# A change to a kernel

A Trainium2 kernel in raw Bass for eight cores. Each change is traced through the code before it is run; then its result is given, and at the end why.

## The inputs

From the reference program:

~~~python
kernel_name = 'mk_macaron_d1_jaxref_1024_1fdd2e'
~~~

The reference program's inputs, by name, type and shape, before any split over the cores:

~~~text
L0_attn_x: float32 [8, 2048, 1024]
L0_attn_Wq: float32 [1024, 1024]
L0_attn_Wk: float32 [1024, 1024]
L0_attn_Wv: float32 [1024, 1024]
L0_attn_Wo: float32 [1024, 1024]
L0_attn_Wg1: float32 [1024, 64]
L0_attn_Wg2: float32 [64, 1024]
L0_attn_gamma: float32 [1024]
L0_attn_beta: float32 [1024]
L0_ffn_w_gate: float32 [2816, 1024]
L0_ffn_w_up: float32 [2816, 1024]
L0_ffn_w_down: float32 [1024, 2816]
~~~

## The kernel

This version passes the check below.

~~~python
import numpy as np
import ml_dtypes
from contextlib import ExitStack
import concourse.bass as bass
import concourse.mybir as mybir
from concourse.bass_utils import run_bass_kernel_spmd
F32 = mybir.dt.float32
BF16 = mybir.dt.bfloat16
I32 = mybir.dt.int32
I16 = mybir.dt.int16
AF = mybir.ActivationFunctionType
ALU = mybir.AluOpType
AX = mybir.AxisListType
NTOK, DM, TILE = 2048, 1024, 128
NT = NTOK // TILE
DK = DM // TILE
FFI = 2816
NKI = FFI // TILE
H, HD = 16, 64
CH = [(0, 512), (512, 512), (1024, 512), (1536, 512), (2048, 512), (2560, 256)]
HP = {"A": (0, 1536), "B": (1536, 1280)}
NG = 8
GTOK = 256
P_64 = float(2.0 ** 64)
P_M64 = float(2.0 ** -64)
HSC = float(np.float32(1.0) / np.float32(12.0)) * 2.0 ** 63
HMIN = 0.5e-12 * 2.0 ** 63
M16 = float(2.0 ** -16)
KEEP = int(-64)
EPS = 1e-5
WPIECES = ([("g", r, 0, DM) for r in range(NKI)] + [("u", r, 0, DM) for r in range(NKI)]
           + [("d", r, c, w) for r in range(DK) for c, w in ((0, 1024), (1024, 1024), (2048, 768))])
class Idle:
    def __getattr__(self, name):
        return lambda *a, **k: Idle()
class Signals:
    def __init__(self, nc, es):
        self.nc, self.es = nc, es
        self.h, self.n, self.value = {}, {}, {}
        self.counting = True
    def sem(self, name):
        if name not in self.h:
            self.h[name] = self.es.enter_context(self.nc.semaphore(name))
            self.n[name] = 0
        return self.h[name]
    def done(self, instr, name, *key, by=1):
        instr.then_inc(self.sem(name), by)
        self.n[name] += by
        self.value[(name,) + key] = name, self.n[name]
        return instr
    def landed(self, instr, name, *key):
        return self.done(instr, name, *key, by=16)
    def same(self, old, new):
        self.value[new] = self.value[old]
    def at(self, name, *key):
        if self.counting:
            return None, 1
        sem, n = self.value[(name,) + key]
        return self.h[sem], n
    def start_over(self):
        self.counting = False
        self.n = {k: 0 for k in self.n}
def build_program():
    nc = bass.Bass("TRN2", target_bir_lowering=False)
    dx = nc.dram_tensor("x", [NTOK, DM], F32, kind="ExternalInput").ap()
    dw = {n: nc.dram_tensor("w" + n, [DM, DM], F32, kind="ExternalInput").ap()
          for n in ("q", "k", "v", "o")}
    dwg1 = nc.dram_tensor("wg1", [128, DK * HD], F32, kind="ExternalInput").ap()
    dwg2 = nc.dram_tensor("wg2", [HD, DM], F32, kind="ExternalInput").ap()
    dgb = nc.dram_tensor("d_gb", [128, 2 * DK], F32, kind="ExternalInput").ap()
    dwf = {"g": nc.dram_tensor("wgate", [FFI, DM], F32, kind="ExternalInput").ap(),
           "u": nc.dram_tensor("wup", [FFI, DM], F32, kind="ExternalInput").ap(),
           "d": nc.dram_tensor("wdown", [DM, FFI], F32, kind="ExternalInput").ap()}
    dcos = nc.dram_tensor("d_cosr", [128, NTOK], BF16, kind="ExternalInput").ap()
    dsin = nc.dram_tensor("d_sinr", [128, NTOK], BF16, kind="ExternalInput").ap()
    dp128 = nc.dram_tensor("d_p128t", [128, 128], BF16, kind="ExternalInput").ap()
    dident = nc.dram_tensor("d_ident", [128, 128], BF16, kind="ExternalInput").ap()
    dmask = nc.dram_tensor("d_mask4", [128, 512], BF16, kind="ExternalInput").ap()
    dbmask = nc.dram_tensor("d_bmask", [128, 128], BF16, kind="ExternalInput").ap()
    dout = nc.dram_tensor("out", [NTOK, DM], F32, kind="ExternalOutput").ap()
    s_x1 = nc.dram_tensor("s_x1", [NTOK, DM], F32).ap()
    s_x2 = nc.dram_tensor("s_x2", [NTOK, DM], F32).ap()
    s_w = {n: nc.dram_tensor("s_w" + n, [128, NKI * DM], BF16).ap() for n in ("g", "u", "d")}
    s_a = {n: nc.dram_tensor("s_a" + n, [DM, DM], BF16).ap() for n in ("q", "k", "v", "o")}
    es = ExitStack()
    S = Signals(nc, es)
    done, landed, at = S.done, S.landed, S.at
    rows = lambda t: slice(t * TILE, (t + 1) * TILE)
    wb = lambda ap: ap.rearrange("p (b w) -> p b w", w=16)
    def over16(ap, nb):
        return ap[:, 0:nb].unsqueeze(2).broadcast_to([128, nb, 16])
    def sb(stack):
        return lambda n, c, d, p=128: stack.enter_context(nc.sbuf_tensor(n, [p, c], d))
    B = sb(es)
    ident = B("ident", 128, BF16)
    p128t = B("p128t", 128, BF16)
    mask4 = B("mask4", 512, BF16)
    cosr = B("cosr", NTOK, BF16)
    sinr = B("sinr", NTOK, BF16)
    wg1 = B("wg1b", DK * HD, BF16)
    wg2 = B("wg2b", DM, BF16)
    gb = B("gb", 2 * DK, F32)
    bmask = B("bmask", 128, BF16)
    half = B("half", 1, F32)
    mhalf = B("mhalf", 1, F32)
    def ffn_tensors(f, order):
        st = ExitStack()
        A = sb(st)
        z = {}
        for n in order:
            z["W" + n] = A(f"W{n}{f}", NKI * DM, BF16)
        z["xin"] = [A(f"xin{f}_{i}", DM, F32) for i in range(4)]
        z["xn"] = A(f"xn{f}", DM, F32)
        z["cx"] = A(f"cx{f}", DM, I16)
        z["xq"] = A(f"xq{f}", DM, BF16)
        z["xqT"] = [A(f"xqT{f}_{i}", DM, BF16) for i in range(2)]
        z["st6"] = A(f"st6{f}", 12, F32)
        z["mv"] = A(f"mv{f}", 2, F32)
        z["rs"] = [A(f"rs{f}_{i}", 4, F32) for i in range(2)]
        for p, nb in (("x", 64), ("h", 96)):
            z["bm" + p] = A(f"bm{p}{f}", nb, F32)
            z["sh" + p] = A(f"sh{p}{f}", nb, F32)
            z["iv" + p] = A(f"iv{p}{f}", nb, F32)
        tail = ExitStack()
        T = sb(tail)
        z["h"] = {p: T(f"h{p}{f}", HP[p][1], F32) for p in "AB"}
        z["hq"] = {p: T(f"hq{p}{f}", HP[p][1], BF16) for p in "AB"}
        z["hqT"] = T(f"hqT{f}", FFI, BF16)
        z["ch"] = T(f"ch{f}", 1536, I16)
        z["sg"] = [T(f"sg{f}_{i}", 512, F32) for i in range(2)]
        tail.close()
        return st, z
    stack, Z0 = ffn_tensors(0, "gud")
    wst = ExitStack()
    A = sb(wst)
    wl = [A(f"wl{i}", DM, F32) for i in range(3)]
    wc = [A(f"wc{i}", DM, I16) for i in range(2)]
    wq = [A(f"wq{i}", DM, BF16) for i in range(2)]
    wbm = A("wbm", 64, F32)
    wsh = [A(f"wsh{i}", 64, F32) for i in range(2)]
    wiv = A("wiv", 64, F32)
    wst.close()
    stack.close()
    ast = ExitStack()
    A = sb(ast)
    aw = {"q": A("awq", 8192, BF16), "k": A("awk", 8192, BF16)}
    vt = [[A(f"vt{i}_{j}", DM, BF16) for j in range(2)] for i in range(2)]
    ktm = [A(f"ktm{j}", DM, BF16) for j in range(2)]
    aw["v"] = A("awv", 8192, BF16)
    aw["o"] = A("awo", 8192, BF16)
    xl = [A(f"xl{i}", DM, F32) for i in range(3)]
    A("Wg_ahead", NKI * DM, BF16)
    xr = [A(f"xr{i}", DM, F32) for i in range(2)]
    xb = [A(f"xb{i}", DM, BF16) for i in range(2)]
    xnT = A("xnT", DK * GTOK, BF16)
    qs = [A(f"qs{i}", 512, BF16) for i in range(2)]
    qc = [A(f"qc{i}", 512, BF16) for i in range(2)]
    qr = [A(f"qr{i}", 512, BF16) for i in range(2)]
    qkf = {n: [A(f"{n}f{i}", DK * GTOK, BF16) for i in range(2)] for n in "qk"}
    g1 = [A(f"g1_{i}", GTOK, BF16) for i in range(2)]
    th = A("th", DM, F32)
    sTm = [A(f"sTm{i}", 512, BF16) for i in range(4)]
    S32 = A("S32", 512, F32)
    Sb = [A(f"Sb{i}", DM, BF16) for i in range(2)]
    og = A("og", DM, F32)
    yb = A("yb", DM, BF16)
    yT = A("yT", DM, BF16)
    a6 = A("a6", 12, F32)
    amv = A("amv", 2, F32)
    ars = [A(f"ars{i}", 4, F32) for i in range(3)]
    o6 = A("o6", 12, F32)
    omv = A("omv", 2, F32)
    ors = [A(f"ors{i}", 4, F32) for i in range(2)]
    ast.close()
    stack, Z1 = ffn_tensors(1, "udg")
    stack.close()
    ZF = [Z0, Z1]
    XSRC, XDST = [dx, s_x2], [s_x1, dout]
    pst = ExitStack()
    PS = lambda n, c, d: pst.enter_context(nc.psum_tensor(n, [128, c], d))
    psg = [PS(f"psg{i}", 512, F32) for i in range(2)]
    psu = [PS(f"psu{i}", 512, F32) for i in range(2)]
    psd = PS("psd", 1024, F32)
    psT = [PS(f"psT{i}", 1024, BF16) for i in range(2)]
    pst.close()
    psP = [PS(f"psP{i}", 512, F32) for i in range(2)]
    psR = PS("psR", 512, F32)
    psC = [PS(f"psC{i}", 512, F32) for i in range(2)]
    psO = PS("psO", 1024, F32)
    psY = PS("psY", 1024, BF16)
    pst.close()
    def sync_program(y):
        for name, dst, src in (("ident", ident, dident), ("p128t", p128t, dp128),
                               ("mask4", mask4, dmask), ("cosr", cosr, dcos),
                               ("sinr", sinr, dsin), ("gb", gb, dgb),
                               ("bmask", bmask, dbmask)):
            landed(y.dma_start(out=dst[:], in_=src), "ld_" + name)
        for i, (n, r, c, w) in enumerate(WPIECES):
            if i >= 3:
                y.wait_ge(*at("w_rounded", i - 3))
            landed(y.dma_start(out=wl[i % 3][:, 0:w], in_=dwf[n][rows(r), c:c + w]),
                   f"ld_wl{i % 3}", i)
            if i == 40:
                for t in range(3):
                    landed(y.dma_start(out=Z0["xin"][t][:], in_=dx[rows(t), :]),
                           f"ld_xin0_{t}", t)
        for n in "gud":
            y.wait_ge(*at("w_resident", [i for i, p in enumerate(WPIECES) if p[0] == n][-1]))
            landed(y.dma_start(out=s_w[n], in_=Z0["W" + n][:]), "st_w", n)
        ffn_traffic(y, 0)
        attention_traffic(y)
        ffn_traffic(y, 1)
        for i in range(4):
            y.wait_ge(*at(f"st_x1_{i}", NT - 4 + i))
    def ffn_traffic(y, f):
        xin = ZF[f]["xin"]
        for t in range(NT):
            if t + 3 < NT:
                if t >= 1:
                    y.wait_ge(*at(f"st_x{f}_{(t - 1) % 4}", t - 1))
                landed(y.dma_start(out=xin[(t + 3) % 4][:], in_=XSRC[f][rows(t + 3), :]),
                       f"ld_xin{f}_{(t + 3) % 4}", t + 3)
            y.wait_ge(*at(f"x_added{f}", t))
            landed(y.dma_start(out=XDST[f][rows(t), :], in_=xin[t % 4][:]),
                   f"st_x{f}_{t % 4}", t)
    def attention_traffic(y):
        for t in range(NT - 4, NT):
            y.wait_ge(*at(f"st_x0_{t % 4}", t))
        for t in range(3):
            landed(y.dma_start(out=xl[t][:], in_=s_x1[rows(t), :]), f"ld_xl{t % 3}", t)
        for n in "qkvo":
            y.wait_ge(*at("st_a" + n))
            landed(y.dma_start(out=aw[n][:].rearrange("p (k c) -> p k c", c=DM),
                               in_=s_a[n].rearrange("(k p) c -> p k c", p=128)), "ld_a" + n)
        y.wait_ge(*at("st_w", "d"))
        landed(y.dma_start(out=Z1["Wg"][:], in_=s_w["g"]), "ld_Wg1")
        for c in range(NT):
            if c + 3 < NT:
                y.wait_ge(*at("x_normed", c))
                landed(y.dma_start(out=xl[c % 3][:], in_=s_x1[rows(c + 3), :]),
                       f"ld_xl{c % 3}", c + 3)
            if c >= 2:
                y.wait_ge(*at("att_added", c - 2))
                landed(y.dma_start(out=s_x2[rows(c - 2), :], in_=xr[c % 2][:]),
                       f"st_xr{c % 2}", c - 2)
                y.wait_ge(*at(f"st_xr{c % 2}", c - 2))
            landed(y.dma_start(out=xr[c % 2][:], in_=s_x1[rows(c), :]), f"ld_xr{c % 2}", c)
        for c in (NT - 2, NT - 1):
            y.wait_ge(*at("att_added", c))
            landed(y.dma_start(out=s_x2[rows(c), :], in_=xr[c % 2][:]), f"st_xr{c % 2}", c)
        y.wait_ge(*at("intra", NT - 1, 1))
        landed(y.dma_start(out=Z1["Wu"][:], in_=s_w["u"]), "ld_Wu1")
        y.wait_ge(*at("wo", NT - 1, 1))
        landed(y.dma_start(out=Z1["Wd"][:], in_=s_w["d"]), "ld_Wd1")
        for t in range(3):
            y.wait_ge(*at(f"st_xr{t % 2}", t))
            y.wait_ge(*at("att_added", NT - 1))
            y.wait_ge(*at(f"st_xr{NT % 2}", NT - 2))
            y.wait_ge(*at(f"st_xr{(NT - 1) % 2}", NT - 1))
            landed(y.dma_start(out=Z1["xin"][t][:], in_=s_x2[rows(t), :]), f"ld_xin1_{t}", t)
    def tensor_program(t):
        t.wait_ge(*at("ld_ident"))
        for i, (n, r, c, w) in enumerate(WPIECES):
            t.wait_ge(*at("w_quantised", i))
            if i >= 2:
                t.wait_ge(*at("w_resident", i - 2))
            for s in range(w // 128):
                m = t.transpose(psT[i % 2][:, s * 128:(s + 1) * 128],
                                wq[i % 2][:, s * 128:(s + 1) * 128], ident[:])
            done(m, "w_turned", i)
        ffn_tensor(t, 0)
        attention_tensor(t)
        ffn_tensor(t, 1)
    def ffn_tensor(t, f):
        z = ZF[f]
        k = {"turn": 0}
        def turn(src, s0, n, waits, name, *key):
            b = k["turn"] % 2
            if k["turn"] >= 2:
                t.wait_ge(*at(f"turned_out{f}", k["turn"] - 2))
            for s in range(n):
                m = t.transpose(psT[b][:, s * 128:(s + 1) * 128],
                                src[:, (s0 + s) * 128:(s0 + s + 1) * 128], ident[:])
            done(m, f"turned{f}", k["turn"])
            k["turn"] += 1
        def x_turn(i):
            t.wait_ge(*at("x_quantised", f, i))
            turn(z["xq"], 0, 8, None, "x", i)
        def h_turn(i, p):
            t.wait_ge(*at("h_quantised", f, i, p))
            n = HP[p][1] // 128
            turn(z["hq"][p], 0, 8, None, p, i, 0)
            turn(z["hq"][p], 8, n - 8, None, p, i, 1)
        def gate_up(i, c):
            m0, mw = CH[c]
            n = i * 6 + c
            if c == 0:
                t.wait_ge(*at(f"xT_ready{f}", i))
            if n >= 2:
                t.wait_ge(*at(f"h_made{f}", n - 2))
            xT = z["xqT"][i % 2]
            for w, ps, name in (("g", psg, "gate"), ("u", psu, "gu")):
                if f == 1 and n == 0:
                    t.wait_ge(*at(f"ld_W{w}1"))
                for kk in range(DK):
                    m = t.matmul(ps[n % 2][:, 0:mw], xT[:, kk * 128:(kk + 1) * 128],
                                 z["W" + w][:, kk * FFI + m0:kk * FFI + m0 + mw],
                                 start=(kk == 0), stop=(kk == DK - 1))
                done(m, f"{name}{f}", i, c)
        def down(i):
            t.wait_ge(*at(f"hT_ready{f}", i))
            if i >= 1:
                t.wait_ge(*at(f"x_added{f}", i - 1))
            if f == 1 and i == 0:
                t.wait_ge(*at("ld_Wd1"))
            for hf in range(2):
                for kk in range(NKI):
                    m = t.matmul(psd[:, hf * 512:(hf + 1) * 512],
                                 z["hqT"][:, kk * 128:(kk + 1) * 128],
                                 z["Wd"][:, kk * DM + hf * 512:kk * DM + (hf + 1) * 512],
                                 start=(kk == 0), stop=(kk == NKI - 1))
            done(m, f"down{f}", i)
        if f == 0:
            t.wait_ge(*at("w_resident", len(WPIECES) - 1))
        x_turn(0)
        for i in range(NT):
            gate_up(i, 0)
            gate_up(i, 1)
            if i >= 1:
                h_turn(i - 1, "B")
            gate_up(i, 2)
            if i >= 1:
                down(i - 1)
            if i + 1 < NT:
                x_turn(i + 1)
            gate_up(i, 3)
            h_turn(i, "A")
            gate_up(i, 4)
            gate_up(i, 5)
        h_turn(NT - 1, "B")
        down(NT - 1)
    def turn_order(f):
        out = [("x", 0, 0)]
        for i in range(NT):
            if i >= 1:
                out += [("B", i - 1, 0), ("B", i - 1, 1)]
            if i + 1 < NT:
                out += [("x", i + 1, 0)]
            out += [("A", i, 0), ("A", i, 1)]
        return out + [("B", NT - 1, 0), ("B", NT - 1, 1)]
    def attention_tensor(t):
        p = {"P": 0, "Y": 0}
        def turn8(src, off, waits=()):
            n = p["Y"]
            if n >= 1:
                t.wait_ge(*at("y_bank_free", n - 1))
            for s in range(8):
                m = t.transpose(psY[:, s * 128:(s + 1) * 128], src(s), ident[:])
            done(m, "y_bank", n)
            p["Y"] += 1
        def next_P():
            n = p["P"]
            if n >= 2:
                t.wait_ge(*at("P_free", n - 2))
            p["P"] += 1
            return n, psP[n % 2]
        def x_turn(c):
            t.wait_ge(*at("x_normed", c))
            turn8(lambda s: xb[c % 2][:, s * 128:(s + 1) * 128], 0)
        def project(n, g, u):
            i, ps = next_P()
            if u == 0 and g == 0:
                t.wait_ge(*at("ld_a" + n))
            if u == 0 and n == "q":
                t.wait_ge(*at("axT_ready", 2 * g + 1))
            for e in range(2):
                m_ = 2 * u + e
                for kk in range(DK):
                    m = t.matmul(ps[:, e * 256:(e + 1) * 256],
                                 aw[n][:, kk * DM + m_ * 128:kk * DM + (m_ + 1) * 128],
                                 xnT[:, kk * GTOK:(kk + 1) * GTOK],
                                 start=(kk == 0), stop=(kk == DK - 1))
            done(m, "P", i)
        def rotate(n, g, u):
            i = (g * 2 + (n == "k")) * 4 + u
            t.wait_ge(*at("qk_silu", i))
            if i >= 1:
                t.wait_ge(*at("qk_sin", i - 1))
            if i == 0:
                t.wait_ge(*at("ld_p128t"))
            done(t.matmul(psR[:], p128t[:], qs[i % 2][:], start=True, stop=True), "rotated", i)
        def values(g, j):
            for hf in range(2):
                i, ps = next_P()
                if g == 0 and j == 0 and hf == 0:
                    t.wait_ge(*at("ld_av"))
                for kk in range(DK):
                    m = t.matmul(ps[:], xnT[:, kk * GTOK + j * 128:kk * GTOK + (j + 1) * 128],
                                 aw["v"][:, kk * DM + hf * 512:kk * DM + (hf + 1) * 512],
                                 start=(kk == 0), stop=(kk == DK - 1))
                done(m, "P", i)
        def k_turn(g, j):
            t.wait_ge(*at("qk_rope", (g * 2 + 1) * 4 + 3))
            kf = qkf["k"][g % 2]
            turn8(lambda s: kf[:, s * GTOK + j * 128:s * GTOK + (j + 1) * 128], 0)
        def gate1(g):
            i, ps = next_P()
            if g == 0:
                t.wait_ge(*at("ld_g12"))
            for kk in range(DK):
                m = t.matmul(ps[0:64, 0:GTOK], wg1[:, kk * HD:(kk + 1) * HD],
                             xnT[:, kk * GTOK:(kk + 1) * GTOK],
                             start=(kk == 0), stop=(kk == DK - 1))
            done(m, "P", i)
        def gate2(c):
            g, j = c // 2, c % 2
            t.wait_ge(*at("g1_ready", g))
            for hf in range(2):
                i, ps = next_P()
                m = t.matmul(ps[:], g1[g % 2][0:64, j * 128:(j + 1) * 128],
                             wg2[0:64, hf * 512:(hf + 1) * 512], start=True, stop=True)
                done(m, "P", i)
        def scores(c, b):
            g, j = c // 2, c % 2
            if b == 0:
                t.wait_ge(*at("qk_rope", (g * 2 + 1) * 4 + 3))
                if c >= 1:
                    t.wait_ge(*at("state_added", c - 1))
            else:
                t.wait_ge(*at("masked", c, 0, 1))
            for m_ in range(4):
                for e in range(2):
                    o = (4 * b + m_) * GTOK + j * 128
                    rs = slice(e * 64, (e + 1) * 64)
                    m = t.matmul(psC[e][:, m_ * 128:(m_ + 1) * 128],
                                 qkf["k"][g % 2][rs, o:o + 128], qkf["q"][g % 2][rs, o:o + 128],
                                 start=True, stop=True)
            done(m, "scored", c, b)
        def intra(c, b):
            g, j = c // 2, c % 2
            if b == 0:
                t.wait_ge(*at("vt_ready", c))
                if c >= 1:
                    t.wait_ge(*at("o_gated", c - 1))
            t.wait_ge(*at("masked", c, b, 1))
            if c >= 1 and b == 0:
                t.wait_ge(*at("state_bf", c - 1))
            v = vt[g % 2][j]
            for m_ in range(4):
                hm = 4 * b + m_
                if c >= 1:
                    o = hm * GTOK + j * 128
                    t.matmul(psO[:, hm * 128:(hm + 1) * 128], qkf["q"][g % 2][:, o:o + 128],
                             Sb[(c - 1) % 2][:, hm * 128:(hm + 1) * 128],
                             start=(m_ == 0), stop=False)
                for e in range(2):
                    m = t.matmul(psO[:, hm * 128 + e * 64:hm * 128 + (e + 1) * 64],
                                 sTm[2 * b + e][:, m_ * 128:(m_ + 1) * 128],
                                 v[:, hm * 128 + e * 64:hm * 128 + (e + 1) * 64],
                                 start=(c == 0 and m_ == 0 and e == 0),
                                 stop=(m_ == 3 and e == 1))
            done(m, "intra", c, b)
        def state(c):
            g, j = c // 2, c % 2
            t.wait_ge(*at("ktm_ready", c))
            t.wait_ge(*at("masked", c, 1, 1))
            for m_ in range(8):
                m = t.matmul(psC[m_ // 4][:, (m_ % 4) * 128:(m_ % 4 + 1) * 128],
                             ktm[j][:, m_ * 128:(m_ + 1) * 128],
                             vt[g % 2][j][:, m_ * 128:(m_ + 1) * 128], start=True, stop=True)
            done(m, "state_mm", c)
        def y_turn(c):
            t.wait_ge(*at("y_normed", c))
            turn8(lambda s: yb[:, s * 128:(s + 1) * 128], 0)
        def out_proj(c):
            t.wait_ge(*at("yT_ready", c))
            if c == 0:
                t.wait_ge(*at("ld_ao"))
            for hf in range(2):
                i, ps = next_P()
                for kk in range(DK):
                    m = t.matmul(ps[:], yT[:, kk * 128:(kk + 1) * 128],
                                 aw["o"][:, kk * DM + hf * 512:kk * DM + (hf + 1) * 512],
                                 start=(kk == 0), stop=(kk == DK - 1))
                done(m, "P", i)
                S.same(("P", i), ("wo", c, hf))
        def prepare(n, g, u, last):
            project(n, g, u)
            if last is not None:
                rotate(*last)
        x_turn(0)
        x_turn(1)
        for n in "qk":
            for u in range(4):
                project(n, 0, u)
                if u >= 1:
                    rotate(n, 0, u - 1)
            rotate(n, 0, 3)
        values(0, 0)
        values(0, 1)
        k_turn(0, 0)
        k_turn(0, 1)
        gate1(0)
        x_turn(2)
        x_turn(3)
        for g in range(NG):
            more = g + 1 < NG
            for j in range(2):
                c = 2 * g + j
                n = "qk"[j]
                scores(c, 0)
                if more:
                    project(n, g + 1, 0)
                else:
                    gate2(c)
                intra(c, 0)
                scores(c, 1)
                if more:
                    project(n, g + 1, 1)
                    rotate(n, g + 1, 0)
                intra(c, 1)
                if c + 1 < NT:
                    state(c)
                if more:
                    project(n, g + 1, 2)
                    rotate(n, g + 1, 1)
                    gate2(c)
                if c >= 1:
                    y_turn(c - 1)
                if more:
                    project(n, g + 1, 3)
                    rotate(n, g + 1, 2)
                if c >= 1:
                    out_proj(c - 1)
                if more:
                    rotate(n, g + 1, 3)
            if more:
                values(g + 1, 0)
                k_turn(g + 1, 0)
                values(g + 1, 1)
                k_turn(g + 1, 1)
                gate1(g + 1)
                if g + 2 < NG:
                    x_turn(2 * g + 4)
                    x_turn(2 * g + 5)
        y_turn(NT - 1)
        out_proj(NT - 1)
    def p_order():
        out = []
        for n in "qk":
            out += [(n, 0, u) for u in range(4)]
        out += [("v", j, hf) for j in range(2) for hf in range(2)] + [("g1", 0, 0)]
        for g in range(NG):
            more = g + 1 < NG
            for j in range(2):
                c = 2 * g + j
                n = "qk"[j]
                if more:
                    out += [(n, g + 1, u) for u in range(3)]
                out += [("z", c, 0), ("z", c, 1)]
                if more:
                    out += [(n, g + 1, 3)]
                if c >= 1:
                    out += [("o", c - 1, 0), ("o", c - 1, 1)]
            if more:
                out += [("v", 2 * g + 2 + j, hf) for j in range(2) for hf in range(2)]
                out += [("g1", g + 1, 0)]
        return out + [("o", NT - 1, 0), ("o", NT - 1, 1)]
    def y_order():
        out = [("x", 0), ("x", 1), ("k", 0), ("k", 1), ("x", 2), ("x", 3)]
        for g in range(NG):
            out += [("y", c) for c in (2 * g - 1, 2 * g) if c >= 0]
            if g + 1 < NG:
                out += [("k", 2 * g + 2), ("k", 2 * g + 3)]
                if g + 2 < NG:
                    out += [("x", 2 * g + 4), ("x", 2 * g + 5)]
        return out + [("y", NT - 1)]
    PUSE = {u: i for i, u in enumerate(p_order())}
    YUSE = {u: i for i, u in enumerate(y_order())}
    TUSE = {u: i for i, u in enumerate(turn_order(0))}
    def scalar_program(s):
        s.wait_ge(*at("half_set"))
        for i, (n, r, c, w) in enumerate(WPIECES):
            s.wait_ge(*at("w_scaled", i))
            if i >= 2:
                s.wait_ge(*at("w_quantised", i - 2))
            done(s.activation(wc[i % 2][:, 0:w], wl[i % 3][:, 0:w].bitcast(I32), AF.Identity,
                              bias=half[:, 0:1], scale=M16), "w_rounded", i)
            if i >= 1:
                w_out(s, i - 1)
        w_out(s, len(WPIECES) - 1)
        ffn_scalar(s, 0)
        attention_scalar(s)
        ffn_scalar(s, 1)
    def w_out(s, i):
        n, r, c, w = WPIECES[i]
        k0, kn = c // 128, w // 128
        width = DM if n == "d" else FFI
        dst = Z0["W" + n][:].rearrange("p (k q) -> p k q", q=width)[
            :, k0:k0 + kn, r * 128:(r + 1) * 128]
        s.wait_ge(*at("w_turned", i))
        done(s.copy(dst, psT[i % 2][:, 0:w].rearrange("p (k q) -> p k q", q=128)),
             "w_resident", i)
    def ffn_scalar(s, f):
        z = ZF[f]
        def normalise(i):
            s.wait_ge(*at(f"rs_ready{f}", i))
            if i >= 1:
                s.wait_ge(*at(f"x_rounded{f}", i - 1))
            r = z["rs"][i % 2]
            done(s.activation(z["xn"][:], z["xin"][i % 4][:], AF.Identity,
                              bias=r[:, 2:3], scale=r[:, 1:2]), f"x_normed{f}", i)
        def round_x(i):
            s.wait_ge(*at("x_scaled", f, i))
            if i >= 1:
                s.wait_ge(*at("x_quantised", f, i - 1))
            done(s.activation(z["cx"][:], z["xn"][:].bitcast(I32), AF.Identity,
                              bias=half[:, 0:1], scale=M16), f"x_rounded{f}", i)
        def round_h(i, p):
            s.wait_ge(*at("h_scaled", f, i, p))
            w = HP[p][1]
            done(s.activation(z["ch"][:, 0:w], z["h"][p][:].bitcast(I32), AF.Identity,
                              bias=half[:, 0:1], scale=M16), f"h_rounded{f}", i, p)
        def silu(i, c):
            n = i * 6 + c
            mw = CH[c][1]
            s.wait_ge(*at(f"gate{f}", i, c))
            if n >= 2:
                s.wait_ge(*at(f"h_made{f}", n - 2))
            done(s.activation(z["sg"][n % 2][:, 0:mw], psg[n % 2][:, 0:mw], AF.Silu),
                 f"silu{f}", n)
        def x_out(i):
            u = TUSE[("x", i, 0)]
            s.wait_ge(*at(f"turned{f}", u))
            done(s.copy(z["xqT"][i % 2][:], psT[u % 2][:]), f"turned_out{f}", u)
            S.same((f"turned_out{f}", u), (f"xT_ready{f}", i))
        def h_out(i, p):
            k0 = HP[p][0] // 128
            for hf in range(2):
                u = TUSE[(p, i, hf)]
                n = 8 if hf == 0 else HP[p][1] // 128 - 8
                o = (k0 + 8 * hf) * 128
                s.wait_ge(*at(f"turned{f}", u))
                done(s.copy(z["hqT"][:, o:o + n * 128], psT[u % 2][:, 0:n * 128]),
                     f"turned_out{f}", u)
            S.same((f"turned_out{f}", u), (f"hT_ready{f}", i))
        normalise(0)
        round_x(0)
        x_out(0)
        for i in range(NT):
            silu(i, 0)
            if i >= 1:
                round_h(i - 1, "B")
            silu(i, 1)
            if i + 1 < NT:
                normalise(i + 1)
            if i >= 1:
                h_out(i - 1, "B")
            silu(i, 2)
            round_h(i, "A")
            if i + 1 < NT:
                round_x(i + 1)
                x_out(i + 1)
            silu(i, 3)
            h_out(i, "A")
            silu(i, 4)
            silu(i, 5)
        round_h(NT - 1, "B")
        h_out(NT - 1, "B")
    def attention_scalar(s):
        def normalise(c):
            s.wait_ge(*at("ars_ready", c))
            if c >= 2:
                s.wait_ge(*at("y_bank", YUSE[("x", c - 2)]))
            r = ars[c % 3]
            done(s.activation(xb[c % 2][:], xl[c % 3][:], AF.Identity,
                              bias=r[:, 2:3], scale=r[:, 1:2]), "x_normed", c)
        def bank_out(dst, u, name=None, *key):
            s.wait_ge(*at("y_bank", u))
            done(s.copy(dst, psY[:].rearrange("p (k q) -> p k q", q=128)), "y_bank_free", u)
            if name:
                S.same(("y_bank_free", u), (name,) + key)
        def x_out(c):
            g, j = c // 2, c % 2
            if g >= 1:
                s.wait_ge(*at("P", PUSE[("g1", g - 1, 0)]))
            dst = xnT[:].rearrange("p (k q) -> p k q", q=GTOK)[:, :, j * 128:(j + 1) * 128]
            bank_out(dst, YUSE[("x", c)], "axT_ready", c)
        def k_out(c):
            if c >= 2:
                s.wait_ge(*at("state_mm", c - 2))
            bank_out(ktm[c % 2][:].rearrange("p (k q) -> p k q", q=128), YUSE[("k", c)],
                     "ktm_ready", c)
        def y_out(c):
            u = YUSE[("y", c)]
            s.wait_ge(*at("y_bank", u))
            if c >= 1:
                s.wait_ge(*at("wo", c - 1, 1))
            if c == 0:
                s.wait_ge(*at("ld_gb"))
            for k in range(DK):
                m = s.activation(yT[:, k * 128:(k + 1) * 128], psY[:, k * 128:(k + 1) * 128],
                                 AF.Identity, bias=gb[:, DK + k:DK + k + 1],
                                 scale=gb[:, k:k + 1])
            done(m, "y_bank_free", u)
            S.same(("y_bank_free", u), ("yT_ready", c))
        def silu(n, g, u):
            i = (g * 2 + (n == "k")) * 4 + u
            use = PUSE[(n, g, u)]
            s.wait_ge(*at("P", use))
            if i >= 2:
                s.wait_ge(*at("rotated", i - 2))
                s.wait_ge(*at("qk_cos", i - 2))
            done(s.activation(qs[i % 2][:], psP[use % 2][:], AF.Silu), "qk_silu", i)
            S.same(("qk_silu", i), ("P_free", use))
        def v_out(c):
            g, j = c // 2, c % 2
            if c >= 4:
                s.wait_ge(*at("state_mm", c - 4))
            for hf in range(2):
                use = PUSE[("v", c, hf)]
                s.wait_ge(*at("P", use))
                done(s.copy(vt[g % 2][j][:, hf * 512:(hf + 1) * 512], psP[use % 2][:]),
                     "vt_half", c, hf)
                S.same(("vt_half", c, hf), ("P_free", use))
            S.same(("vt_half", c, 1), ("vt_ready", c))
        def g1_out(g):
            use = PUSE[("g1", g, 0)]
            s.wait_ge(*at("P", use))
            done(s.copy(g1[g % 2][0:64, :], psP[use % 2][0:64, 0:GTOK]), "g1_ready", g)
            S.same(("g1_ready", g), ("P_free", use))
        def tanh(c):
            if c >= 1:
                s.wait_ge(*at("o_gated", c - 1))
            for hf in range(2):
                use = PUSE[("z", c, hf)]
                s.wait_ge(*at("P", use))
                done(s.activation(th[:, hf * 512:(hf + 1) * 512], psP[use % 2][:], AF.Tanh,
                                  scale=0.5), "th_half", c, hf)
                S.same(("th_half", c, hf), ("P_free", use))
        def y_norm(c):
            s.wait_ge(*at("ors_ready", c))
            if c >= 1:
                s.wait_ge(*at("y_bank", YUSE[("y", c - 1)]))
            r = ors[c % 2]
            done(s.activation(yb[:], og[:], AF.Identity, bias=r[:, 2:3], scale=r[:, 1:2]),
                 "y_normed", c)
        normalise(0)
        normalise(1)
        x_out(0)
        x_out(1)
        for n in "qk":
            for u in range(4):
                silu(n, 0, u)
        v_out(0)
        v_out(1)
        normalise(2)
        k_out(0)
        k_out(1)
        g1_out(0)
        normalise(3)
        x_out(2)
        x_out(3)
        for g in range(NG):
            more = g + 1 < NG
            for j in range(2):
                c = 2 * g + j
                n = "qk"[j]
                if more:
                    silu(n, g + 1, 0)
                    silu(n, g + 1, 1)
                    silu(n, g + 1, 2)
                tanh(c)
                if c >= 1:
                    y_out(c - 1)
                if more:
                    silu(n, g + 1, 3)
                y_norm(c)
                if g + 2 < NG:
                    normalise(2 * g + 4 + j)
            if more:
                v_out(2 * g + 2)
                k_out(2 * g + 2)
                v_out(2 * g + 3)
                k_out(2 * g + 3)
                g1_out(g + 1)
                if g + 2 < NG:
                    x_out(2 * g + 4)
                    x_out(2 * g + 5)
        y_out(NT - 1)
    def block_scale(v, tag, src, nb, bm, sh, iv, *key):
        done(v.tensor_reduce(bm[:, 0:nb], wb(src), AX.X, ALU.max, apply_absolute_value=True),
             tag + "_max", *key)
        v.wait_ge(*at(tag + "_max", *key))
        done(v.tensor_scalar(sh[:, 0:nb], bm[:, 0:nb], HSC, HMIN, ALU.mult, ALU.max),
             tag + "_sh", *key)
        v.wait_ge(*at(tag + "_sh", *key))
        done(v.reciprocal(iv[:, 0:nb], sh[:, 0:nb]), tag + "_inv", *key)
        v.wait_ge(*at(tag + "_inv", *key))
        done(v.scalar_tensor_tensor(wb(src), wb(src), P_M64, over16(iv, nb),
                                    ALU.mult, ALU.mult), tag + "_scaled", *key)
    def block_grid(v, tag, c16, sh, nb, dst, *key):
        w = nb * 16
        done(v.tensor_scalar(c16[:, 0:w], c16[:, 0:w], KEEP, None, ALU.bitwise_and),
             tag + "_cut", *key)
        v.wait_ge(*at(tag + "_cut", *key))
        done(v.scalar_tensor_tensor(wb(dst), wb(c16[:, 0:w].bitcast(BF16)), P_64,
                                    over16(sh, nb), ALU.mult, ALU.mult),
             tag + "_quantised", *key)
    def vector_program(v):
        v.memset(mhalf[:], -0.5)
        done(v.memset(half[:], 31.5), "half_set")
        for i, (n, r, c, w) in enumerate(WPIECES):
            v.wait_ge(*at(f"ld_wl{i % 3}", i))
            block_scale(v, "w", wl[i % 3][:, 0:w], w // 16, wbm, wsh[i % 2], wiv, i)
            if i >= 1:
                w_grid(v, i - 1)
        w_grid(v, len(WPIECES) - 1)
        ffn_vector(v, 0)
        attention_vector(v)
        ffn_vector(v, 1)
    def w_grid(v, i):
        w = WPIECES[i][3]
        v.wait_ge(*at("w_rounded", i))
        if i >= 2:
            v.wait_ge(*at("w_turned", i - 2))
        block_grid(v, "w", wc[i % 2], wsh[i % 2], w // 16, wq[i % 2][:, 0:w], i)
    def ffn_vector(v, f):
        z = ZF[f]
        def statistics(i):
            x = z["xin"][i % 4]
            v.wait_ge(*at(f"ld_xin{f}_{i % 4}", i))
            if i >= 1:
                v.wait_ge(*at(f"rs_ready{f}", i - 1))
            v.bn_stats(z["st6"][:, 0:6], x[:, 0:512])
            done(v.bn_stats(z["st6"][:, 6:12], x[:, 512:1024]), f"x_stats{f}", i)
            v.wait_ge(*at(f"x_stats{f}", i))
            done(v.bn_aggr(z["mv"][:], z["st6"][:]), f"x_var{f}", i)
        def scale_x(i):
            v.wait_ge(*at(f"x_normed{f}", i))
            block_scale(v, f"x", z["xn"][:], 64, z["bmx"], z["shx"], z["ivx"], f, i)
        def grid_x(i):
            v.wait_ge(*at(f"x_rounded{f}", i))
            if i >= 1:
                v.wait_ge(*at(f"turned{f}", TUSE[("x", i - 1, 0)]))
            block_grid(v, "x", z["cx"], z["shx"], 64, z["xq"][:], f, i)
        def make_h(i, c):
            n = i * 6 + c
            m0, mw = CH[c]
            p = "A" if c < 3 else "B"
            o = m0 - HP[p][0]
            v.wait_ge(*at(f"silu{f}", n))
            v.wait_ge(*at(f"gu{f}", i, c))
            if c in (0, 3) and i >= 1:
                v.wait_ge(*at(f"h_rounded{f}", i - 1, p))
            done(v.tensor_tensor(z["h"][p][:, o:o + mw], z["sg"][n % 2][:, 0:mw],
                                 psu[n % 2][:, 0:mw], ALU.mult), f"h_made{f}", n)
        def scale_h(i, p):
            v.wait_ge(*at(f"h_made{f}", i * 6 + (2 if p == "A" else 5)))
            block_scale(v, "h", z["h"][p][:], HP[p][1] // 16, z["bmh"], z["shh"], z["ivh"],
                        f, i, p)
        def grid_h(i, p):
            v.wait_ge(*at(f"h_rounded{f}", i, p))
            if i >= 1:
                v.wait_ge(*at(f"turned{f}", TUSE[(p, i - 1, 1)]))
            block_grid(v, "h", z["ch"], z["shh"], HP[p][1] // 16, z["hq"][p][:], f, i, p)
        def add_x(i):
            x = z["xin"][i % 4]
            v.wait_ge(*at(f"down{f}", i))
            done(v.scalar_tensor_tensor(x[:], psd[:], 0.5, x[:], ALU.mult, ALU.add),
                 f"x_added{f}", i)
        statistics(0)
        scale_x(0)
        statistics(1)
        grid_x(0)
        for i in range(NT):
            if i >= 1:
                scale_h(i - 1, "B")
            make_h(i, 0)
            if i >= 1:
                grid_h(i - 1, "B")
            make_h(i, 1)
            make_h(i, 2)
            scale_h(i, "A")
            if i + 1 < NT:
                scale_x(i + 1)
            grid_h(i, "A")
            if i + 1 < NT:
                grid_x(i + 1)
            if i + 2 < NT:
                statistics(i + 2)
            if i >= 1:
                add_x(i - 1)
            make_h(i, 3)
            make_h(i, 4)
            make_h(i, 5)
        scale_h(NT - 1, "B")
        grid_h(NT - 1, "B")
        add_x(NT - 1)
    def attention_vector(v):
        def statistics(c):
            v.wait_ge(*at(f"ld_xl{c % 3}", c))
            if c >= 1:
                v.wait_ge(*at("ars_ready", c - 1))
            x = xl[c % 3]
            v.bn_stats(a6[:, 0:6], x[:, 0:512])
            done(v.bn_stats(a6[:, 6:12], x[:, 512:1024]), "a_stats", c)
            v.wait_ge(*at("a_stats", c))
            done(v.bn_aggr(amv[:], a6[:]), "a_var", c)
        def rope(n, g, u):
            i = (g * 2 + (n == "k")) * 4 + u
            gs = slice(g * GTOK, (g + 1) * GTOK)
            two = lambda ap: ap.rearrange("p (m q) -> p m q", q=GTOK)
            over = lambda ap: ap[:, gs].unsqueeze(1).broadcast_to([128, 2, GTOK])
            dst = qkf[n][g % 2][:, 2 * u * GTOK:(2 * u + 2) * GTOK]
            v.wait_ge(*at("qk_silu", i))
            if i == 0:
                v.wait_ge(*at("ld_cosr"))
                v.wait_ge(*at("ld_sinr"))
            done(v.tensor_tensor(two(qc[i % 2][:]), two(qs[i % 2][:]), over(cosr), ALU.mult),
                 "qk_cos", i)
            v.wait_ge(*at("rotated", i))
            done(v.tensor_tensor(two(qr[i % 2][:]), two(psR[:]), over(sinr), ALU.mult),
                 "qk_sin", i)
            v.wait_ge(*at("qk_sin", i))
            if g >= 2 and u == 0 and n == "q":
                v.wait_ge(*at("intra", 2 * g - 3, 1))
            if g >= 2 and u == 0 and n == "k":
                v.wait_ge(*at("scored", 2 * g - 3, 1))
            done(v.tensor_tensor(dst, qc[i % 2][:], qr[i % 2][:], ALU.add), "qk_rope", i)
        def mask(c, b):
            v.wait_ge(*at("scored", c, b))
            if c == 0 and b == 0:
                v.wait_ge(*at("ld_mask4"))
            if c >= 1:
                v.wait_ge(*at("intra", c - 1, b))
            for e in range(2):
                done(v.tensor_tensor(sTm[2 * b + e][:], psC[e][:], mask4[:], ALU.mult),
                     "masked", c, b, e)
        def add_state(c):
            v.wait_ge(*at("state_mm", c))
            if c >= 1:
                v.wait_ge(*at("state_bf", c - 1))
            for e in range(2):
                rs = slice(e * 64, (e + 1) * 64)
                for hf in range(2):
                    dst = S32[rs, hf * 256:(hf + 1) * 256].rearrange("p (m q) -> p m q", q=64)
                    src = psC[hf][rs, :].rearrange("p (m q) -> p m q", q=128)[
                        :, :, e * 64:(e + 1) * 64]
                    if c == 0:
                        m = v.tensor_copy(dst, src)
                    else:
                        m = v.tensor_tensor(dst, dst, src, ALU.add)
            done(m, "state_added", c)
        def gate_o(c):
            v.wait_ge(*at("intra", c, 1))
            v.wait_ge(*at("th_half", c, 1))
            if c >= 1:
                v.wait_ge(*at("y_normed", c - 1))
                v.wait_ge(*at("ors_ready", c - 1))
            done(v.scalar_tensor_tensor(og[:], th[:], 1.0, psO[:], ALU.add, ALU.mult),
                 "o_gated", c)
            v.wait_ge(*at("o_gated", c))
            v.bn_stats(o6[:, 0:6], og[:, 0:512])
            done(v.bn_stats(o6[:, 6:12], og[:, 512:1024]), "o_stats", c)
            v.wait_ge(*at("o_stats", c))
            done(v.bn_aggr(omv[:], o6[:]), "o_var", c)
        def add_out(c):
            x = xr[c % 2]
            v.wait_ge(*at(f"ld_xr{c % 2}", c))
            for hf in range(2):
                use = PUSE[("o", c, hf)]
                v.wait_ge(*at("P", use))
                xs = x[:, hf * 512:(hf + 1) * 512]
                done(v.tensor_tensor(xs, xs, psP[use % 2][:], ALU.add), "att_half", c, hf)
                S.same(("att_half", c, hf), ("P_free", use))
            S.same(("att_half", c, 1), ("att_added", c))
        statistics(0)
        statistics(1)
        for n in "qk":
            for u in range(4):
                rope(n, 0, u)
        statistics(2)
        statistics(3)
        for g in range(NG):
            more = g + 1 < NG
            for j in range(2):
                c = 2 * g + j
                n = "qk"[j]
                mask(c, 0)
                mask(c, 1)
                if more:
                    rope(n, g + 1, 0)
                if c + 1 < NT:
                    add_state(c)
                if more:
                    rope(n, g + 1, 1)
                gate_o(c)
                if more:
                    rope(n, g + 1, 2)
                if c >= 1:
                    add_out(c - 1)
                if more:
                    rope(n, g + 1, 3)
                if g + 2 < NG:
                    statistics(2 * g + 4 + j)
        add_out(NT - 1)
    def pool_program(g):
        g.wait_ge(*at("half_set"))
        landed(g.dma_start(out=wg1[:], in_=dwg1), "ld_g12", 0)
        landed(g.dma_start(out=wg2[0:64, :], in_=dwg2), "ld_g12")
        for n in "qkvo":
            landed(g.dma_start(out=s_a[n], in_=dw[n]), "st_a" + n)
        ffn_pool(g, 0)
        attention_pool(g)
        ffn_pool(g, 1)
    def inverse_root(g, mv, r, eps, tag, key):
        done(g.tensor_scalar(r[:, 0:1], mv[:, 1:2], eps, None, ALU.add), tag + "_a", *key)
        g.wait_ge(*at(tag + "_a", *key))
        done(g.tensor_tensor(r[:, 1:2], r[:, 0:1], mhalf[:], ALU.pow), tag + "_b", *key)
        done(g.tensor_scalar(r[:, 3:4], mv[:, 0:1], -1.0, None, ALU.mult), tag + "_c", *key)
        g.wait_ge(*at(tag + "_b", *key))
        g.wait_ge(*at(tag + "_c", *key))
        done(g.tensor_tensor(r[:, 2:3], r[:, 3:4], r[:, 1:2], ALU.mult), tag, *key)
    def ffn_pool(g, f):
        z = ZF[f]
        for i in range(NT):
            g.wait_ge(*at(f"x_var{f}", i))
            if i >= 2:
                g.wait_ge(*at(f"x_normed{f}", i - 2))
            inverse_root(g, z["mv"], z["rs"][i % 2], EPS, f"rs_ready{f}", (i,))
    def attention_pool(g):
        def a_root(c):
            g.wait_ge(*at("a_var", c))
            if c >= 3:
                g.wait_ge(*at("x_normed", c - 3))
            inverse_root(g, amv, ars[c % 3], EPS, "ars_ready", (c,))
        def o_root(c):
            g.wait_ge(*at("o_var", c))
            inverse_root(g, omv, ors[c % 2], 4 * EPS, "ors_ready", (c,))
        def state_out(c):
            g.wait_ge(*at("state_added", c))
            if c >= 2:
                g.wait_ge(*at("intra", c - 1, 1))
            four = lambda ap: ap.rearrange("p (m e q) -> p m e q", e=2, q=64)
            done(g.tensor_tensor(
                four(Sb[c % 2][:]),
                S32[:].rearrange("p (m q) -> p m q", q=64).unsqueeze(2)
                .broadcast_to([128, 8, 2, 64]),
                bmask[:].rearrange("p (e q) -> p e q", q=64).unsqueeze(1)
                .broadcast_to([128, 8, 2, 64]), ALU.mult), "state_bf", c)
        for c in range(4):
            a_root(c)
        g.wait_ge(*at("ld_bmask"))
        for gr in range(NG):
            for j in range(2):
                c = 2 * gr + j
                if c < NT - 1:
                    state_out(c)
                o_root(c)
                if gr + 2 < NG:
                    a_root(2 * gr + 4 + j)
    def whole(tensor, vector, scalar, pool, sync):
        sync_program(sync)
        pool_program(pool)
        vector_program(vector)
        scalar_program(scalar)
        tensor_program(tensor)
    whole(Idle(), Idle(), Idle(), Idle(), Idle())
    S.start_over()
    blk = es.enter_context(nc.Block())
    blk.sync(sync_program)
    blk.gpsimd(pool_program)
    blk.vector(vector_program)
    blk.scalar(scalar_program)
    blk.tensor(tensor_program)
    es.close()
    return nc
def _host_consts():
    BASE = 10000.0
    inv_freq = BASE ** (-(np.arange(32, dtype=np.float64) * 2.0) / 64.0)
    pos = np.arange(NTOK, dtype=np.float64)
    ang = pos[:, None] * inv_freq[None, :]
    cos32 = np.cos(ang).T
    sin32 = np.sin(ang).T
    cosr = np.tile(cos32, (4, 1)).astype(ml_dtypes.bfloat16)
    sinr = np.tile(sin32, (4, 1)).astype(ml_dtypes.bfloat16)
    P64 = np.zeros((64, 64), np.float32)
    for i in range(32):
        P64[i, i + 32] = -1.0
        P64[i + 32, i] = 1.0
    P128 = np.zeros((128, 128), np.float32)
    P128[0:64, 0:64] = P64
    P128[64:128, 64:128] = P64
    p128t = P128.T.astype(ml_dtypes.bfloat16)
    ident = np.eye(128, dtype=np.float32).astype(ml_dtypes.bfloat16)
    mask = np.triu(np.ones((128, 128), np.float32))
    mask4 = np.tile(mask, (1, 4)).astype(ml_dtypes.bfloat16)
    return cosr, sinr, p128t, ident, mask4
def kernel(L0_attn_x, L0_attn_Wq, L0_attn_Wk, L0_attn_Wv, L0_attn_Wo,
           L0_attn_Wg1, L0_attn_Wg2, L0_attn_gamma, L0_attn_beta,
           L0_ffn_w_gate, L0_ffn_w_up, L0_ffn_w_down):
    x = np.ascontiguousarray(np.asarray(L0_attn_x, dtype=np.float32))
    B = x.shape[0]
    cosr, sinr, p128t, ident, mask4 = _host_consts()
    f32 = lambda a: np.ascontiguousarray(np.asarray(a, np.float32))
    by_k = lambda a: f32(np.asarray(a, np.float32).reshape(DK, 128, -1).transpose(1, 0, 2)
                         .reshape(128, -1))
    gb = np.concatenate([f32(L0_attn_gamma).reshape(DK, 128).T,
                         f32(L0_attn_beta).reshape(DK, 128).T], axis=1)
    common = {
        "wq": f32(L0_attn_Wq), "wk": f32(L0_attn_Wk), "wv": f32(L0_attn_Wv),
        "wo": f32(L0_attn_Wo), "wg1": by_k(L0_attn_Wg1), "wg2": f32(L0_attn_Wg2),
        "d_gb": f32(gb), "wgate": f32(L0_ffn_w_gate), "wup": f32(L0_ffn_w_up),
        "wdown": f32(L0_ffn_w_down), "d_cosr": cosr, "d_sinr": sinr, "d_p128t": p128t,
        "d_ident": ident, "d_mask4": mask4,
        "d_bmask": np.kron(np.eye(2), np.ones((64, 64))).astype(ml_dtypes.bfloat16),
    }
    nc = build_program()
    in_maps = [dict(common, x=np.ascontiguousarray(x[b])) for b in range(B)]
    res = run_bass_kernel_spmd(nc, in_maps, core_ids=list(range(B)))
    return np.stack([res.results[b]["out"] for b in range(B)], axis=0)
~~~

## The check

Each version is built for the chip and then run in the instruction-level simulator with its race detector on. The run must end, and the outputs must be finite and agree with the reference within bounds. A version can fail by a data race, a semaphore race, a deadlock, NaN or inf, wrong values, a read of memory that it has not written, or a refusal by the build. The simulator fills memory that was never written with NaN and refuses most reads of bytes that still belong to an earlier tile.

## Change 1, to the kernel above

~~~diff
--- before.py
+++ after.py
@@ -128,6 +128,7 @@
         z["hqT"] = T(f"hqT{f}", FFI, BF16)
         z["ch"] = T(f"ch{f}", 1536, I16)
         z["sg"] = [T(f"sg{f}_{i}", 512, F32) for i in range(2)]
+        z["su"] = [T(f"su{f}_{i}", 512, F32) for i in range(2)]
         tail.close()
         return st, z
     stack, Z0 = ffn_tensors(0, "gud")
@@ -297,7 +298,7 @@
             if c == 0:
                 t.wait_ge(*at(f"xT_ready{f}", i))
             if n >= 2:
-                t.wait_ge(*at(f"h_made{f}", n - 2))
+                t.wait_ge(*at(f"up_out{f}", n - 2))
             xT = z["xqT"][i % 2]
             for w, ps, name in (("g", psg, "gate"), ("u", psu, "gu")):
                 if f == 1 and n == 0:
@@ -629,6 +630,8 @@
                 s.wait_ge(*at(f"h_made{f}", n - 2))
             done(s.activation(z["sg"][n % 2][:, 0:mw], psg[n % 2][:, 0:mw], AF.Silu),
                  f"silu{f}", n)
+            s.wait_ge(*at(f"gu{f}", i, c))
+            done(s.copy(z["su"][n % 2][:, 0:mw], psu[n % 2][:, 0:mw]), f"up_out{f}", n)
         def x_out(i):
             u = TUSE[("x", i, 0)]
             s.wait_ge(*at(f"turned{f}", u))
@@ -844,17 +847,6 @@
             if i >= 1:
                 v.wait_ge(*at(f"turned{f}", TUSE[("x", i - 1, 0)]))
             block_grid(v, "x", z["cx"], z["shx"], 64, z["xq"][:], f, i)
-        def make_h(i, c):
-            n = i * 6 + c
-            m0, mw = CH[c]
-            p = "A" if c < 3 else "B"
-            o = m0 - HP[p][0]
-            v.wait_ge(*at(f"silu{f}", n))
-            v.wait_ge(*at(f"gu{f}", i, c))
-            if c in (0, 3) and i >= 1:
-                v.wait_ge(*at(f"h_rounded{f}", i - 1, p))
-            done(v.tensor_tensor(z["h"][p][:, o:o + mw], z["sg"][n % 2][:, 0:mw],
-                                 psu[n % 2][:, 0:mw], ALU.mult), f"h_made{f}", n)
         def scale_h(i, p):
             v.wait_ge(*at(f"h_made{f}", i * 6 + (2 if p == "A" else 5)))
             block_scale(v, "h", z["h"][p][:], HP[p][1] // 16, z["bmh"], z["shh"], z["ivh"],
@@ -876,11 +868,8 @@
         for i in range(NT):
             if i >= 1:
                 scale_h(i - 1, "B")
-            make_h(i, 0)
             if i >= 1:
                 grid_h(i - 1, "B")
-            make_h(i, 1)
-            make_h(i, 2)
             scale_h(i, "A")
             if i + 1 < NT:
                 scale_x(i + 1)
@@ -891,9 +880,6 @@
                 statistics(i + 2)
             if i >= 1:
                 add_x(i - 1)
-            make_h(i, 3)
-            make_h(i, 4)
-            make_h(i, 5)
         scale_h(NT - 1, "B")
         grid_h(NT - 1, "B")
         add_x(NT - 1)
@@ -1024,11 +1010,31 @@
         done(g.tensor_tensor(r[:, 2:3], r[:, 3:4], r[:, 1:2], ALU.mult), tag, *key)
     def ffn_pool(g, f):
         z = ZF[f]
-        for i in range(NT):
+        def make_h(i, c):
+            n = i * 6 + c
+            m0, mw = CH[c]
+            p = "A" if c < 3 else "B"
+            o = m0 - HP[p][0]
+            g.wait_ge(*at(f"silu{f}", n))
+            g.wait_ge(*at(f"up_out{f}", n))
+            if c in (0, 3) and i >= 1:
+                g.wait_ge(*at(f"h_rounded{f}", i - 1, p))
+            done(g.tensor_tensor(z["h"][p][:, o:o + mw], z["sg"][n % 2][:, 0:mw],
+                                 z["su"][n % 2][:, 0:mw], ALU.mult), f"h_made{f}", n)
+        def root(i):
             g.wait_ge(*at(f"x_var{f}", i))
             if i >= 2:
                 g.wait_ge(*at(f"x_normed{f}", i - 2))
             inverse_root(g, z["mv"], z["rs"][i % 2], EPS, f"rs_ready{f}", (i,))
+        root(0)
+        root(1)
+        for i in range(NT):
+            for c in range(4):
+                make_h(i, c)
+            if i + 2 < NT:
+                root(i + 2)
+            make_h(i, 4)
+            make_h(i, 5)
     def attention_pool(g):
         def a_root(c):
             g.wait_ge(*at("a_var", c))
~~~

### Trace

1. The diff, hunk by hunk.
   - `ffn_tensors`: adds `z["su"]`, two [128, 512] F32 buffers, at the end of the tail.
   - `gate_up`: the bank-free wait on `h_made{f}` n-2 becomes `up_out{f}` n-2.
   - `silu`: adds a wait on `gu{f}` and a ScalarE copy psu[n%2] -> su[n%2], which increments `up_out{f}`.
   - `ffn_vector`: `make_h` and its six calls per trip go.
   - `ffn_pool`: `make_h` runs on GpSimd from sg and su; roots become root(0), root(1), then root(i+2) after make_h(i,3).

2. Space, in bytes per partition.
   - Base: 256+256+1024+4096+4096+1024+2048+64+256+4+4 = 13128.
   - FFN body: weights 135168, xin 16384, xn 4096, cx 2048, xq 2048, xqT 4096, st6 48, mv 8, rs 32, scales 3*256+3*384 = 1920; sum 165848.
   - Tail: h 11264, hq 5632, hqT 5632, ch 3072, sg 4096, su 4096; sum 33792.
   - Total: 212768. The Trainium skill puts the usable size at about 208 KiB, 224 less 16 of DMA scratch, which is 212992. That leaves 224 bytes.
   - If each tensor is rounded to 32 bytes, half and mhalf add 56, st6 16, mv 24 and rs 32, giving 212896 with 96 left.
   - The sum fits, but any further hidden reservation could break it. No printed line shows one.

3. What lies under su? Offsets are from the end of the base. su[0] is 195544..197592 and su[1] is 197592..199640.
   - The prologue's wl..wiv take 165848+... in an earlier stack position, from 165848 only if the body stays open. In fact `wst` opens after `tail.close()` and before `stack.close()`, so they span 165848..187352, below su.
   - Attention: 135168 through Wg_ahead, then xr, xb, xnT, qs/qc/qr, qkf, g1, th, sTm, S32, Sb and og reach 193536. yb ends at 195584, yT at 197632, and a6..ors at 197824. So su aliases the end of yb, yT and the small statistics tensors.

4. Can attention write those bytes while su of FFN 0 is still read? The first writer is `bn_stats(a6...)`, after `ld_xl0`. Sync issues that load only after the `st_x0_*` waits, and the last store follows `x_added0` of tile 15. That follows down(15), hT_ready, h_quantised and h_made(95), the last read of su[1]. Ordered.

5. Can FFN 1 write su while yT or ors is still read? The first copy waits for `gu1` (0,0). That matmul stands behind `xT_ready1`, which goes back through x_normed1, rs_ready1 and x_var1 to `ld_xin1_0`. That load waits `att_added` 15, which needs the last out_proj's read of yT. y_norm(15) read ors before yT was made, and a_root(15) and normalise(15) are earlier still. Ordered.

6. PSUM reuse. PE rewrites psg[n%2] and psu[n%2] after `up_out` n-2.
   - Is the silu read of psg covered, when only the copy increments that semaphore? Silu also reads psg and precedes the copy on ScalarE, whose queue the Trainium skill calls strict FIFO. FIFO issue alone does not state read completion, but `gate_up` also needs nothing stronger than `y_out` does, which frees psY by its last activation only. More directly, both are streaming reads on one pipeline in order.
   - The copy itself waits `gu{f}`, so PE has finished that bank; the next write, n+1, is in the other bank.

7. sg and su overwriting. `silu` waits `h_made{f}` n-2 before its activation and the copy comes after it. Both sg[n%2] and su[n%2] were read by the make_h that raised that count. Closed for n=2 (count 1) and for n=95 (count 94).

8. Legality on GpSimd. `g.tensor_tensor` takes sg, su and h, all SBUF F32 at the same partitions; no PSUM operand remains. The copy on ScalarE writes SBUF. Multiplication of the same fp32 values leaves h unchanged.

9. h buffers. Pool writes h["A"] at c=0 after `h_rounded` (i-1,"A"), so VectorE's in-place scaling and ScalarE's rounding have both ended. c=1 and c=2 follow on Pool. The same holds for B at c=3. `scale_h` waits h_made of 6i+2 or 6i+5. Pool instructions complete per semaphore on all cores, and earlier slices belong to the same cores, partition by partition. At the start of FFN 0, h overlies wl: silu0 comes after all w_out calls, and those follow w_quantised of every piece.

10. The removed vector waits were on silu, gu and h_rounded. VectorE now reads only h, behind h_made. Its other waits (x_normed, h_rounded, turned, down) are kept. shh and bmh are still reused in VectorE order, and ch is rewritten only after `h_scaled`, which follows the prior `block_grid`.

11. Deadlock, first trip. root(0) releases normalise(0), scale_x(0) and statistics(1), whose x_var releases root(1). round_x, grid_x, x_turn and x_out give xT_ready(0). silu(0,0..2) with copies feed make_h(0,0..2), then scale_h(0,A) proceeds. normalise(1) has rs_ready(1).
    - Pool make_h(0,3) needs silu(0,3), behind x_out(1). That needs x_turn(1) and grid_x(1), which VectorE reaches after scale_h, scale_x(1) and grid_h(0,A). None of these needs root(2).
    - root(2) needs statistics(2), issued next on VectorE; its rs_ready(1) is already met.

12. Middle trip i=5. Pool's root(7) waits x_var(7). VectorE reaches statistics(7) after grid_x(6), and xin 7 is loaded at t=4, after x_added(3), an add done in trip 4. silu(5,4) needs h_made(32), already made. silu(6,0) needs h_made(34), which follows root(7); VectorE's way to statistics(7) needs no silu of trip 6. add_x(4) needs down(4), issued before x_turn(6). No cycle appears.

13. Last trip. At i=14 and 15 no root is issued; make_h(15,5) feeds scale_h(15,B), h_out, down and add_x. Pool goes on to attention only then, and its a_root waits a_var anyway. `up_out` and `h_made` each have a single incrementing engine, so no other increments meet a wait.

14. Weighing. Ordering, values and operands hold. The riskiest new access is the ScalarE copy into su over yT and ors, closed by `t.wait_ge(*at(f"xT_ready{f}", i))` behind `att_added` 15. The remaining doubt is the build's space, with 96 to 224 bytes to spare by the printed sums. The forecast is a pass, with a refusal for space as the main alternative.

Verdict before the run: it passes the check (chance of passing: 74 in 100).

### Result

The version was refused by the build.

~~~text
AssertionError: ran out of SBUF while allocating tensor su0_1 (dt.float32[128, 512]); need 2048B, have 1984B (base=227360, top=229344)
  line 1125, in kernel: nc = build_program()
  line 134, in build_program: stack, Z0 = ffn_tensors(0, "gud")
  line 131, in ffn_tensors: z["su"] = [T(f"su{f}_{i}", 512, F32) for i in range(2)]
  line 93, in <lambda>: return lambda n, c, d, p=128: stack.enter_context(nc.sbuf_tensor(n, [p, c], d))
~~~

## Trying a fix

The build finds 1984 bytes between base=227360 and top=229344 while `su0_1` needs 2048: 64 too few. Step 2 left 96 bytes after padding to 32. Its sum puts 210848 bytes before `su0_1`, so the reported base implies 16512 below them, 128 beyond the 16 KiB scratch, and the top is 32 below 224 KiB. These 160 bytes exceed the 96. The added `z["su"]` line sets it off, in both calls of `ffn_tensors`. A repair has to free 64 bytes per FFN phase without narrowing su. `bmx` and `bmh` can be one tensor: both serve only `block_scale` on VectorE, which waits for `_sh`, the completion of bm's only reader, before it goes on. That frees 256 bytes without a new wait.

~~~diff
--- before.py
+++ after.py
@@ -118,6 +118,7 @@
         z["mv"] = A(f"mv{f}", 2, F32)
         z["rs"] = [A(f"rs{f}_{i}", 4, F32) for i in range(2)]
+        bm = A(f"bm{f}", 96, F32)
         for p, nb in (("x", 64), ("h", 96)):
-            z["bm" + p] = A(f"bm{p}{f}", nb, F32)
+            z["bm" + p] = bm
             z["sh" + p] = A(f"sh{p}{f}", nb, F32)
             z["iv" + p] = A(f"iv{p}{f}", nb, F32)
~~~

One 384-byte `bm` replaces 256 plus 384, so `su0_1` fits with 192 bytes to spare, and so does `su1_1`. The tail moves down 256 bytes over attention tensors, but its first writes in FFN 1 still follow `att_added` 15. Sharing is safe since each reduction starts after the previous `_sh` wait. The main risk is a fault that the refusal hid, in the semaphores of the moved `make_h` or in the PSUM release by `up_out`; the traced orders hold, so a pass is likelier. Chance of passing: 83 in 100.

The patched version passed the check.

The run confirms that one shared `bm` cures the space shortage without adding a wait, and that nothing the refusal hid fails the check; the patched version was not run on a chip. The change is kept whole, and no overlap is given up, since VectorE already ran the `block_scale` calls in order. The refusal showed only the first call of `ffn_tensors`; FFN 1 has the same sizes. The 32-byte padding behind the 16512 is likely, not printed.

## Why change 1 failed

Tensors of one open stack lie one after another, so the body and the tail of an FFN phase have to fit together between what the build reserves below and the top. The Trainium skill gives the usable size only as about 208 KiB, and the allocator decides to the byte.

Before the change the tail had no `su`, and the same phase ended 4032 bytes below the top, 64 fewer than the 4096 that `su` needs.

On a chip. The build refuses this version, so no program exists and nothing reaches a chip.

The trace in hindsight. Step 2 went wrong in its conclusion, not its addition: 212768 and the padded 212896 recount correctly. It then wrote "That leaves 224 bytes" and "The sum fits", taking the limit as exactly 212992.

That limit is only approximate, so a margin of 96 to 224 bytes was smaller than the figure's own precision. The exact reservations are not printed in the code. What the code did show was a 4096-byte addition where, by the sums of step 2, only 4192 to 4320 bytes were left below 212992. Step 2 named the danger of a further reservation, and step 14 still ranked a refusal second.

Step 3 places `su` by unpadded offsets. If tensors are padded to 32 bytes, as step 2 considers, `su[0]` of the refused version starts at 195616 from the end of the base, past the end of `yb` at 195584, so its claim that `su` aliases `yb` does not hold there; the overlap with `yT` and the small statistics tensors remains.

Step 6 argues loosely: it closes the `psg` read with "one pipeline in order" and an appeal to `y_out`. The patched version keeps that ordering and passes the check.

To carry over. When added SBUF buffers bring the printed total to within a few hundred bytes of a limit that is known only approximately, treat the fit as undecided and weight a refusal heavily, since alignment and small reservations can consume the margin.
